# A change to a kernel

A Trainium2 kernel in raw Bass. Each change is traced through the code before it is run; then its result is given, and at the end why.

## The inputs

From the reference program:

~~~python
kernel_name = 'mk_macaron_d1_jaxref_r8_10ee32'
_drawn_inputs = setup_inputs
def setup_inputs(seed: int=0):
    np.random.seed(seed)
    _w = jnp.asarray
    def _L0_attn_setup():
        import jax, jax.numpy as jnp
        import numpy as np
        HEADS = 16
        DIM_HEAD = 64
        B, T, C = (4, 256, 128)
        def apply_rope(x):
            d = x.shape[-1]
            seq_len = x.shape[1]
            inv_freq = 1.0 / 10000.0 ** (jnp.arange(0, d, 2, dtype=jnp.float32) / d)
            pos = jnp.arange(seq_len, dtype=jnp.float32)
            ang = pos[:, None] * inv_freq[None, :]
            sin = jnp.sin(ang)[None]
            cos = jnp.cos(ang)[None]
            x1, x2 = (x[..., 0::2], x[..., 1::2])
            rot = jnp.stack([x1 * cos - x2 * sin, x1 * sin + x2 * cos], axis=-1)
            return rot.reshape(x.shape)
        key = jax.random.key(seed)
        ks = jax.random.split(key, 6)
        inner = HEADS * DIM_HEAD
        w = 0.02
        return {'x': jax.random.normal(ks[0], (B, T, C), dtype=jnp.float32), 'Wq': jax.random.normal(ks[1], (C, inner), dtype=jnp.float32) * w, 'Wk': jax.random.normal(ks[2], (C, inner), dtype=jnp.float32) * w, 'Wv': jax.random.normal(ks[3], (C, inner), dtype=jnp.float32) * w, 'Wo': jax.random.normal(ks[4], (inner, C), dtype=jnp.float32) * w, 'bo': jnp.zeros((C,), dtype=jnp.float32)}
    _L0_attn_in = _L0_attn_setup()
    def _L0_ffn_setup():
        import jax, jax.numpy as jnp
        import numpy as np
        B, S, D = (4, 256, 128)
        E, F = (8, 512)
        key = jax.random.key(seed)
        ks = jax.random.split(key, 5)
        x = jax.random.normal(ks[0], (B, S, D), dtype=jnp.float32)
        switch_w = jax.random.normal(ks[1], (D, E), dtype=jnp.float32) * D ** (-0.5)
        switch_b = jnp.zeros((E,), dtype=jnp.float32)
        w1 = jax.random.normal(ks[2], (E, D, F), dtype=jnp.float32) * D ** (-0.5)
        b1 = jnp.zeros((E, F), dtype=jnp.float32)
        w2 = jax.random.normal(ks[3], (E, F, D), dtype=jnp.float32) * F ** (-0.5)
        b2 = jnp.zeros((E, D), dtype=jnp.float32)
        return {'x': x, 'switch_w': switch_w, 'switch_b': switch_b, 'w1': w1, 'b1': b1, 'w2': w2, 'b2': b2}
    _L0_ffn_in = _L0_ffn_setup()
    _d = {'L0_attn_x': _L0_attn_in['x'], 'L0_attn_Wq': _L0_attn_in['Wq'], 'L0_attn_Wk': _L0_attn_in['Wk'], 'L0_attn_Wv': _L0_attn_in['Wv'], 'L0_attn_Wo': _L0_attn_in['Wo'], 'L0_attn_bo': _L0_attn_in['bo'], 'L0_ffn_switch_w': _L0_ffn_in['switch_w'], 'L0_ffn_switch_b': _L0_ffn_in['switch_b'], 'L0_ffn_w1': _L0_ffn_in['w1'], 'L0_ffn_b1': _L0_ffn_in['b1'], 'L0_ffn_w2': _L0_ffn_in['w2'], 'L0_ffn_b2': _L0_ffn_in['b2']}
    _x0 = _d['L0_attn_x']
    _d['L0_attn_x'] = jax.random.normal(jax.random.fold_in(jax.random.key(seed), 1), (8, 512, 128), dtype=_x0.dtype)
    del _x0
    return _d
def setup_inputs(seed=0):
    import zlib
    import numpy as np
    out = dict(_drawn_inputs(seed))
    spreads = {'L0_attn_bo': (0.0, 0.1),
     'L0_ffn_switch_b': (0.0, 0.1),
     'L0_ffn_b1': (0.0, 0.297),
     'L0_ffn_b2': (0.0, 0.1)}
    factors = {'L0_attn_Wq': 8.0, 'L0_attn_Wk': 8.0, 'L0_attn_Wv': 3.143, 'L0_attn_Wo': 2.935}
    for name, (base, spread) in spreads.items():
        noise = np.random.default_rng([zlib.crc32(name.encode()), seed]).standard_normal(out[name].shape)
        drawn = base * np.exp(spread * noise) if base else spread * noise
        out[name] = jnp.asarray(drawn.astype(out[name].dtype))
    for name, factor in factors.items():
        out[name] = (out[name] * factor).astype(out[name].dtype)
    return out
~~~

## The kernel

This version passes the check below. Parts that the changes do not touch are left out, as marked.

~~~python
from contextlib import ExitStack
import numpy as np
import concourse.bass as bass
from concourse import mybir
B, T, D = 8, 512, 128
TILE = 128
NJ = T // TILE
N = B * T
HEADS, DH = 16, 64
PAIRS = HEADS // 2
EX, F = 8, 512
FC = F // 128
# ... lines 13 to 17 left out
XN, XX, GATE, TOK, ROW = 0, D, 2 * D, 2 * D + 1, 2 * D + 2
NOWHERE = 1 << 20
NPL = B
NRAW = 4
# ... lines 22 to 25 left out
SUPER = [[(3, 0, 4)], [(0, 0, 1), (2, 128, 3)], [(1, 0, 2)]]
NG = 2 * len(SUPER)
def macaron_kernel(nc, x, wq, wk, wv, wo, bo, sw, sb_, w1, b1, w2, b2,
                   c_ident, c_mask, c_upper, c_rope, c_small, c_slots, out):
    f32, f32r, bf16, i32 = mybir.dt.float32, mybir.dt.float32r, mybir.dt.bfloat16, mybir.dt.int32
    ALU, ACT, AX = mybir.AluOpType, mybir.ActivationFunctionType, mybir.AxisListType
    ds = bass.ds
    ctx = ExitStack()
    with ctx:
        def sb(name, shape, dt=f32):
            return ctx.enter_context(nc.sbuf_tensor(name, shape, dt))
        def sem(name):
            return ctx.enter_context(nc.semaphore(name))
        region = nc.dram_tensor("routed_rows", [ROWS, ROW], f32).ap()
        x1 = nc.dram_tensor("x_after_ffn1", [N, D], f32).ap()
# ... lines 41 to 47 left out
        small = sb("small", [128, 2, NJ, EX])
# ... lines 49 to 60 left out
        raw = [sb(f"raw{i}", [128, 512]) for i in range(NRAW)]
        bias_hl = sb("bias_hl", [128, 2, 40], f32r)
        bias_raw = sb("bias_raw", [128, 40])
        PL = [sb(f"payload{i}", [128, NJ, ROW]) for i in range(NPL)]
# ... lines 65 to 67 left out
        var = sb("var", [128, B, NJ])
        rstd = sb("rstd", [128, B, NJ])
        mhalf = sb("mhalf", [128, B, NJ])
        xT = sb("xT", [128, T])
# ... lines 72 to 77 left out
        first = sb("first", [128, NJ])
# ... lines 79 to 83 left out
        rk = sb("rk", [128, NJ, EX])
        posf = sb("posf", [128, NJ])
        pos = [sb(f"pos{i}", [128, NJ], i32) for i in range(NPL)]
        cnt = sb("cnt", [1, EX])
        tiles_e = sb("tiles_e", [1, EX])
        tri = sb("tri", [1, EX, EX])
        ends = sb("ends", [1, EX])
        skip = sb("skip", [1, EX])
        sl_e = sb("sl_e", [1, SLOTS])
        sl_r = sb("sl_r", [1, SLOTS])
# ... lines 94 to 118 stand in the diff
        GT = [PT[0][:, :], PT[1][:, :], cosq[:, :], sink[:, :]]
# ... lines 120 to 125 stand in the diff
        prep, bias_hi, bias_in, bias_ld, bf_ld, w2_ld = [sem(n) for n in (
            "prep", "bias_high", "biases_loaded", "bias_rows", "bf16_consts_loaded", "w2_loaded")]
# ... lines 128 to 135 stand in the diff
            "xT", "xsplit", "hidden", "gelu", "hiddenT", "hiddenT_out", "y", "out")]
        l_var, l_rstd, l_xn, l_t, l_hi, l_lo = [sem("ln_" + n) for n in (
# ... lines 138 to 145 stand in the diff
            if not isinstance(v, int) or v > 0:
                e.wait_ge(s, v)
        def wait_here(e, s, v):
            wait(e, s, v)
            e.sem_inc(tick, 1)
        def all_meet(e, k):
# ... lines 152 to 154 left out
        for w, dst, k in ((wq, wqk, 0), (wk, wqk, 2), (wv, wvs, 0)):
# ... lines 156 to 159 left out
        def xrows(src, b):
            return src.rearrange("(b j p) d -> b p j d", p=TILE, j=NJ)[ds(b, 1)].rearrange("o p j d -> p (o j) d")
        for_router, for_attention = (r_var, r_rstd, r_xn), (l_var, l_rstd, l_xn)
        def pool_rstd(e, m, use, at=0, to=1):
            e.wait_ge(use[0], m + 1)
            nc.gpsimd.tensor_tensor(rstd[:, at:to, :], var[:, at:to, :], mhalf[:, at:to, :], ALU.pow).then_inc(use[1], 1)
        def dve_stats(par, at=0):
# ... lines 167 to 171 left out
        def dve_var(use, at=0, to=1):
            nc.vector.drain()
            nc.vector.tensor_scalar(var[:, at:to, :], mv[:, at:to, :, 1], EPS, None, ALU.add).then_inc(use[0], 1)
        def dve_norm(e, m, par, use, at=0):
            wait(e, use[1], m + 1)
            for j in range(NJ):
                last = nc.vector.tensor_scalar(PL[par][:, j, XN:XN + D], PL[par][:, j, XX:XX + D],
                                               mv[:, at, j, 0:1], rstd[:, at, j:j + 1], ALU.subtract, ALU.mult)
            last.then_inc(use[2], 1)
        def pe_norm_T(par, bankT, done):
            for j in range(NJ):
                last = nc.tensor.transpose(bankT[:, 128 * j:128 * j + 128], PL[par][:, j, XN:XN + D], ident[:, :])
            last.then_inc(done, 1)
# ... lines 185 to 188 left out
        def pe_logits(e, n, bankL):
            e.wait_ge(r_xt, n + 1)
            for j in range(NJ):
                last = nc.tensor.matmul(bankL[:, EX * j:EX * j + EX], xT[:, 128 * j:128 * j + 128], swt[:, :],
                                        start=True, stop=True)
            last.then_inc(r_lg, 1)
        def dve_route(e, n, bankL):
            V_ = nc.vector
            e.wait_ge(r_lg, n + 1)
            V_.tensor_tensor(lg[:, :, :], bankL[:, 0:NJ * EX].rearrange("p (j e) -> p j e", j=NJ), sbias[:, :, :], ALU.add)
            V_.drain()
            V_.tensor_reduce(lmax[:, :], lg[:, :, :], AX.X, ALU.max)
            V_.drain()
            top = lmax[:, :].unsqueeze(2).broadcast_to([128, NJ, EX])
            V_.tensor_tensor(ldiff[:, :, :], lg[:, :, :], top, ALU.subtract).then_inc(r_d, 1)
            V_.tensor_tensor(eq[:, :, :], lg[:, :, :], top, ALU.is_equal)
            V_.drain()
            V_.tensor_tensor(eq[:, :, :], eq[:, :, :], small[:, 0], ALU.mult)
            V_.drain()
            V_.tensor_reduce(first[:, :], eq[:, :, :], AX.X, ALU.max)
            V_.drain()
            V_.tensor_tensor(oh[:, :, :], small[:, 0], first[:, :].unsqueeze(2).broadcast_to([128, NJ, EX]), ALU.is_equal)
            V_.drain()
            V_.tensor_copy(ohb[:, :, :], oh[:, :, :])
            V_.tensor_copy(cumb[:, :], cum[:, :]).then_inc(r_oh, 1)
        def act_exp(e, n):
            e.wait_ge(r_d, n + 1)
            nc.scalar.activation(lexp[:, :, :], ldiff[:, :, :], ACT.Exp).then_inc(r_ex, 1)
        def pe_rank(e, n, bankR):
            e.wait_ge(r_oh, n + 1)
            R = bankR[:, 0:NJ * EX]
            nc.tensor.matmul(R, onesb[:, :], cumb[:, :].unsqueeze(1).broadcast_to([128, NJ, EX]), start=True, stop=False)
            for j in range(NJ - 1):
                nc.tensor.matmul(bankR[:, EX * (j + 1):NJ * EX], onesb[:, :],
                                 ohb[:, j:j + 1, :].broadcast_to([128, NJ - 1 - j, EX]), start=False, stop=False)
            nc.tensor.matmul(R, upperb[:, :], ohb[:, :, :], start=False, stop=True).then_inc(r_rk, 1)
# ... lines 225 to 232 stand in the diff
            V_.tensor_tensor(cum[:, :], cum[:, :], ohsum[:, :], ALU.add)
            V_.drain()
            V_.tensor_reduce(posf[:, :], rk[:, :, :], AX.X, ALU.add)
            e.wait_ge(r_ex, n + 1)
            V_.tensor_reduce(lsum[:, :], lexp[:, :, :], AX.X, ALU.add)
            V_.drain()
            V_.reciprocal(lsum[:, :], lsum[:, :])
            V_.tensor_copy(PL[par][:, :, TOK:TOK + 1].bitcast(i32).rearrange("p j o -> p (j o)"), tokens[:, ds(b * NJ, NJ)])
            V_.drain()
            V_.tensor_scalar(PL[par][:, :, GATE], lsum[:, :], 0.5, None, ALU.mult)
            V_.tensor_copy(pos[par][:, :], posf[:, :]).then_inc(r_pos, 1)
        def pool_scatter(e, n, par):
            wait_here(e, r_pos, n + 1)
            for j in range(NJ):
                nc.gpsimd.indirect_dma_start(region, bass.IndirectOffsetOnAxis(ap=pos[par][:, j:j + 1], axis=0),
                                             PL[par][:, j, :], None).then_inc(r_sc[par], 16)
        def pe_counts(e, k):
            e.wait_ge(r_cnt, 2 * k + 1)
            nc.tensor.matmul(bY[:, 0:EX], onesb[:, :], cumb[:, :], start=True, stop=True).then_inc(r_cnt, 1)
        def dve_table(e, k):
# ... lines 253 to 258 left out
            V_.tensor_copy(cumb[:, :], cum[:, :]).then_inc(r_cnt, 1)
            e.wait_ge(r_cnt, 2 * k + 2)
# ... lines 261 to 316 left out
        def experts_pe(e, k):
# ... lines 318 to 331 left out
            def hidden_T(j, s):
                e.wait_ge(e_g, J + j + 1)
                wait(e, e_ge, J + j - 1)
                for c in range(FC):
                    last = nc.tensor.transpose(bT[s % 2][:, 128 * c:128 * c + 128], G[s % 4][:, 128 * c:128 * c + 128],
# ... lines 337 to 363 left out
        def experts_dve(e, k):
# ... lines 365 to 371 left out
            def last(j, s):
# ... lines 373 to 376 left out
                nc.vector.scalar_tensor_tensor(OUT[s % 4], bY[:, 0:D], XS[s][:, GATE:GATE + 1], XS[s][:, XX:XX + D],
                                               ALU.mult, ALU.add).then_inc(e_o, 1)
# ... lines 379 to 385 left out
        def experts_act(e, k, high=None):
            J = k * SLOTS
            def step(j, s):
                if high and isinstance(j, int) and 1 <= j <= NCH - EX:
                    high(EX + j - 1)
                if tile_at(j):
                    e.wait_ge(e_h, J + j + 1)
                    wait(e, e_gt, J + j - 3)
                    nc.scalar.activation(G[s % 4], bS[s % 2][:, :], ACT.Gelu_apprx_tanh).then_inc(e_g, 1)
                if tile_at(j - 1):
                    t = (s - 1) % RING
                    e.wait_ge(e_gt, J + j)
                    wait(e, e_y, J + j - 4)
                    nc.scalar.activation(GT[t % 4], bT[t % 2][:, :], ACT.Copy).then_inc(e_ge, 1)
            stepped(nc.scalar, step, 1)
        def experts_pool(e, k, dst, low=None):
            def step(j, s):
                if low and isinstance(j, int) and j < NCH - EX:
                    low(EX + j)
                wait_here(e, e_o, k * SLOTS + j + 1)
                nc.gpsimd.indirect_dma_start(
                    dst, bass.IndirectOffsetOnAxis(ap=out_tok[s % 4][:, :], axis=0), OUT[s % 4], None,
                    bounds_check=N - 1, oob_is_err=False).then_inc(e_sc[s % 4], 16)
# ... lines 409 to 415 stand in the diff
                with e.Fori(1, PAIRS // 2) as k:
                    for s in range(2):
                        body(b, k * 2 + s, s, False)
            with e.Fori(1, B) as b:
                for s in range(2):
                    body(b, s, s, True)
                with e.Fori(1, PAIRS // 2) as k:
                    for s in range(2):
# ... lines 424 to 433 stand in the diff
            nc.tensor.matmul(bJ[:, :], W[:, o, :], xTb[:, 1, :], start=False, stop=False)
            nc.tensor.matmul(bJ[:, :], W[:, o + 1, :], xTb[:, 0, :], start=False, stop=True)\
                .then_inc(s_pq if which == "q" else s_pk, 1)
        def pe_proj_v(pair):
            hi, lo = wvs[:, 0, ds(pair * 128, 128)], wvs[:, 1, ds(pair * 128, 128)]
            for j in range(NJ):
                o_, c = bJ[:, 128 * j:128 * j + 128], slice(128 * j, 128 * j + 128)
                nc.tensor.matmul(o_, xTb[:, 0, c], hi, start=True, stop=False)
                nc.tensor.matmul(o_, xTb[:, 0, c], lo, start=False, stop=False)
                last = nc.tensor.matmul(o_, xTb[:, 1, c], hi, start=False, stop=True)
            last.then_inc(s_pv, 1)
# ... lines 445 to 458 stand in the diff
        def pe_PT(e, i, g):
            G_ = i * NG + g
            e.wait_ge(s_exp, G_ + 1)
            wait(e, s_pt, G_ - 1)
            w = sum(nb for _, _, nb in SUPER[g % 3])
            for c in range(w):
                last = nc.tensor.transpose(bT[g % 2][:, 128 * c:128 * c + 128], P[g % 3][:, 128 * c:128 * c + 128], ident[:, :])
            last.then_inc(s_T, 1)
        def pe_AV(e, i, par, g):
            G_ = i * NG + g
            e.wait_ge(s_pt, G_ + 1)
            if g == 0:
                e.wait_ge(s_vr, i + 1)
                wait(e, s_norm, i)
            hh = g // 3
            for qt, c0, nb in SUPER[g % 3]:
                u = 4 * hh + qt
                for kb in range(nb):
                    last = nc.tensor.matmul(bO[:, DH * u:DH * u + DH], PT[g % 2][:, c0 + 128 * kb:c0 + 128 * kb + 128],
                                            V[par][:, kb, DH * hh:DH * hh + DH], start=(kb == 0), stop=(kb == nb - 1))
            last.then_inc(s_av, 1)
        def pe_OT(e, i, par):
            e.wait_ge(s_norm, i + 1)
            for j in range(NJ):
                last = nc.tensor.transpose(bJ[:, 128 * j:128 * j + 128], O[par][:, j, :, :].rearrange("p h d -> p (h d)"), ident[:, :])
            last.then_inc(s_ot, 1)
        def pe_Wo(e, i, pair, batch, final):
            e.wait_ge(s_ote, i + 1)
            first_ = isinstance(pair, int) and pair == 0
            if first_:
                wait(e, s_x2, batch)
            for j in range(NJ):
                last = nc.tensor.matmul(bY[:, 128 * j:128 * j + 128], OT[:, 128 * j:128 * j + 128],
                                        wos[:, ds(pair, 1), :].rearrange("p o d -> p (o d)"),
                                        start=(first_ and j == 0), stop=final, skip_group_check=True)
            last.then_inc(s_wo, 1)
        def pe_prepare(e, m):
            e.wait_ge(l_xn, m + 1)
            pe_norm_T(1, bJ, l_t)
        def pe_attention(e):
            def body(b, p, s, peeled):
                i = idx(b, p)
                n = i + 1
                par, npar = s, 1 - s
                first = isinstance(b, int) and peeled and s == 0
# ... lines 504 to 579 stand in the diff
                u = 4 * (g // 3) + qt
                last = nc.vector.tensor_reduce(nmax[par][:, u:u + 1], bS[g % 3][:, c0:c0 + 128 * nb], AX.X, ALU.max, negate=True)
            last.then_inc(s_max, 1)
        swap = [c ^ 1 for c in range(32)]
        def dve_rope(e, n, which):
            done, free, read, parts = (s_pq, s_qt, s_qr, s_qv) if which == "q" else (s_pk, s_kt, s_kr, s_kv)
            C_, S_, o = (cosq, sinq, 0) if which == "q" else (cosk, sink, 2)
            e.wait_ge(done, n + 1)
            wait(e, free, n)
            nc.vector.tensor_tensor(C_[:, :], bJ[:, :], rope[:, o, :], ALU.mult)
# ... lines 590 to 595 stand in the diff
            x_ = PL[0][:, :, XX:XX + D]
            nc.vector.tensor_tensor(x_, bY[:, :].rearrange("p (j d) -> p j d", j=NJ), x_, ALU.add).then_inc(s_x2, 1)
            nc.vector.drain()
            dve_stats(0)
            dve_var(for_router)
        def dve_low(e, m):
            e.wait_ge(l_hi, m + 1)
            nc.vector.tensor_tensor(xTn[:, 1, :], bJ[:, :], xTn[:, 0, :], ALU.subtract).then_inc(l_lo, 1)
        def dve_attention(e):
            def norm(i, par):
                e.wait_ge(s_av, i * NG + NG)
                nc.vector.reciprocal(rinv[:, :], rsum[par][:, :])
                nc.vector.drain()
                nc.vector.tensor_tensor(O[par][:, :, :, :].rearrange("p j h d -> p h j d"),
                                        bO[:, :].rearrange("p (h j d) -> p h j d", h=2, j=NJ),
                                        rinv[:, :].rearrange("p (h j) -> p h j", h=2).unsqueeze(3).broadcast_to([128, 2, NJ, DH]),
                                        ALU.mult).then_inc(s_norm, 1)
            def body(b, p, s, peeled):
                i = idx(b, p)
                n = i + 1
                par, npar = s, 1 - s
# ... lines 617 to 660 stand in the diff
                e.wait_ge(s_max, G_ + 1)
                wait(e, s_T, G_ - 2)
                for qt, c0, nb in SUPER[g % 3]:
                    u = 4 * (g // 3) + qt
                    last = nc.scalar.activation(P[g % 3][:, c0:c0 + 128 * nb], bS[g % 3][:, c0:c0 + 128 * nb], ACT.Exp,
                                                bias=nmax[par][:, u:u + 1], accum_out=rsum[par][:, u:u + 1])
                last.then_inc(s_exp, 1)
            def pt_out(i, g):
                G_ = i * NG + g
                e.wait_ge(s_T, G_ + 1)
                wait(e, s_av, G_ - 1)
                w = 128 * sum(nb for _, _, nb in SUPER[g % 3])
                nc.scalar.activation(PT[g % 2][:, 0:w], bT[g % 2][:, 0:w], ACT.Copy).then_inc(s_pt, 1)
            def v_out(n, par):
                e.wait_ge(s_pv, n + 1)
                wait(e, s_av, (n - 1) * NG)
                nc.scalar.activation(V[par][:, :, :], bJ[:, :].rearrange("p (j d) -> p j d", j=NJ), ACT.Copy).then_inc(s_vr, 1)
            def ot_out(i):
                e.wait_ge(s_ot, i + 1)
                wait(e, s_wo, i)
                nc.scalar.activation(OT[:, :], bJ[:, :], ACT.Copy).then_inc(s_ote, 1)
            def high_(m):
# ... lines 683 to 723 stand in the diff
                    last = nc.gpsimd.tensor_tensor(PL[0][:, j, XX:XX + D], PL[0][:, j, XX:XX + D], bo_bc[:, :], ALU.add)
                last.then_inc(s_bo, 1)
# ... lines 726 to 750 stand in the diff
                wait_here(e, l_lo, m + 1)
                e.dma_start(xTb[:, :, :].bitcast(f32), xTn[:, :, :].bitcast(f32)).then_inc(xb_ld, 16)
# ... lines 753 to 777 stand in the diff
            def tokens_in(b):
                sp.dma_start(PL[b][:, :, XX:XX + D], xrows(x, b)).then_inc(x_ld[b], 16)
            tokens_in(0)
            sp.dma_start(ident[:], c_ident).then_inc(c_ld, 16)
            tokens_in(1)
            sp.dma_start(swt[:], sw).then_inc(c_ld, 16)
            tokens_in(2)
            sp.dma_start(small[:], c_small).then_inc(c_ld, 16)
# ... lines 786 to 789 left out
            for dst, src in ((slot_c, c_slots), (bo_bc, bo.rearrange("(o d) -> o d", o=1).broadcast_to([128, D])),
                             (rope, c_rope)):
                sp.dma_start(dst[:], src).then_inc(c_ld2, 16)
# ... lines 793 to 805 left out
        def _(act):
            act.dma_start(bias_raw[:, 0:32], b1.rearrange("e (a c) -> (e a) c", c=32)).then_inc(bias_in, 16)
            act.dma_start(bias_raw[:, 32:40], b2.rearrange("e (a c) -> (e a) c", c=8)).then_inc(bias_in, 16)
            for c in range(NRAW):
                act.dma_start(raw[c][:, :], chunks[c][0]).then_inc(raw_ld[c], 16)
# ... lines 811 to 838 left out
        def _(pool):
# ... lines 840 to 872 left out
        def _(dve):
# ... lines 874 to 907 left out
        def _(pe):
# ... lines 909 to 936 left out
def _constants():
# ... lines 938 to 946 left out
    small = np.zeros((128, 2, NJ, EX), f)
# ... lines 948 to 977 left out
~~~

## The check

Each version is built for the chip and then run in the instruction-level simulator with its race detector on. The run must end, and the outputs must be finite and agree with the reference within bounds. A version can fail by a data race, a semaphore race, a deadlock, NaN or inf, wrong values, a read of memory that it has not written, or a refusal by the build. The simulator fills memory that was never written with NaN and refuses most reads of bytes that still belong to an earlier tile.

## Change 1, to the kernel above

~~~diff
--- before.py
+++ after.py
@@ -94,25 +94,25 @@
         slot_expert = sb("slot_expert", [1, SLOTS], i32)
         slot_row = sb("slot_row", [1, SLOTS], i32)
         pad_row = sb("pad_row", [1, EX], i32)
-        QT = [sb(f"qT{i}", [128, T]) for i in range(2)]
-        KT = [sb(f"kT{i}", [128, T]) for i in range(2)]
-        cosq, sinq, cosk, sink = [sb(n, [128, T]) for n in ("x_cosq", "x_sinq", "x_cosk", "x_sink")]
+        QL = sb("q_low", [128, T], f32r)
+        QD = [sb(f"q_stack{i}", [128, 2, T], f32r) for i in range(2)]
+        KD = [sb(f"k_stack{i}", [128, 2, 2, T], f32r) for i in range(2)]
+        spare = [PL[i][:, :, :].rearrange("p j c -> p (j c)")[:, 512 * h:512 * h + 512] for i in range(2, NPL) for h in range(2)]
+        cosq, sinq, cosk, sink = spare[0:4]
+        RQ, RK = spare[11], raw[0][:, :]
         P = [sb(f"P{i}", [128, 512]) for i in range(3)]
         ge, ge2 = [P[i][0:1, 0:SLOTS * EX].rearrange("p (s e) -> p s e", e=EX) for i in range(2)]
         cmp32 = P[2][0:1, 0:EX * 32].rearrange("p (e s) -> p e s", s=32)
-        PT = [sb(f"PT{i}", [128, 512]) for i in range(2)]
-        V = [sb(f"V{i}", [128, NJ, 128]) for i in range(2)]
-        O = [sb(f"O{i}", [128, NJ, 2, DH]) for i in range(2)]
-        OT = sb("OT", [128, T])
+        PT, flatV, flatO, OT = spare[4:6], spare[6:8], spare[8:10], spare[10]
+        V = [t.rearrange("p (j d) -> p j d", j=NJ) for t in flatV]
+        O = [t.rearrange("p (j h d) -> p j h d", j=NJ, h=2) for t in flatO]
         WS = [sb(f"WS{i}", [128, 4, 128], f32r) for i in range(2)]
         xTb = sb("xTb", [128, 2, T], f32r)
         xTn = sb("xTn", [128, 2, T], f32r)
         nmax = [sb(f"nmax{i}", [128, 8]) for i in range(2)]
         rsum = [sb(f"rsum{i}", [128, 8]) for i in range(2)]
         rinv = sb("rinv", [128, 8])
-        flatV = [t[:, :, :].rearrange("p j d -> p (j d)") for t in V]
-        flatO = [t[:, :, :, :].rearrange("p j h d -> p (j h d)") for t in O]
-        XS = [t[:, 0:ROW] for t in (*QT, *KT, sinq, cosk, *flatV)]
+        XS = [t[:, 0:ROW] for t in (RQ, xT, sinq, cosk, *flatV)] + [sb("rows6", [128, ROW])[:, :], sb("rows7", [128, ROW])[:, :]]
         XH = [sb(f"xh{i}", [128, 128], f32r) for i in range(2)]
         XL = [sb(f"xl{i}", [128, 128], f32r) for i in range(2)]
         G = [P[0][:, :], P[1][:, :], P[2][:, :], flatO[0]]
@@ -120,6 +120,7 @@
         OUT = [OT[:, 128 * i:128 * i + 128] for i in range(4)]
         out_tok = [sb(f"out_tok{i}", [128, 1], i32) for i in range(4)]
         bank = [ctx.enter_context(nc.psum_tensor(f"bank{i}", [128, 512], f32)) for i in range(8)]
+        bLG, bRK = bank[2][:, 256:512], bank[2][:, 384:512]
         bS, bT, bJ, bO, bY = bank[0:3], bank[3:5], bank[5], bank[6], bank[7]
         c_ld, c_ld2, raw_hi, raw_lo = [sem(n) for n in ("consts_loaded", "late_consts_loaded", "raw_high", "raw_low")]
         raw_ld = [sem(f"raw_loaded{i}") for i in range(NRAW)]
@@ -128,8 +129,8 @@
         spare_st = sem("spare_rows_stored")
         x_ld = [sem(f"x_loaded{i}") for i in range(NPL)]
         r_sc = [sem(f"rows_scattered{i}") for i in range(NPL)]
-        r_var, r_rstd, r_xn, r_t, r_xt, r_lg, r_d, r_ex, r_oh, r_rk, r_rkr, r_pos, r_cnt, r_prow, r_tab, r_pad = [sem("router_" + n) for n in (
-            "var", "rstd", "normed", "transposed", "xT", "logits", "diff", "exp", "onehot", "rank", "rank_read", "pos", "counts", "pad_rows", "table", "padded")]
+        r_var, r_rstd, r_xn, r_t, r_xt, r_lg, r_d, r_ex, r_oh, r_rk, r_pos, r_cnt, r_prow, r_tab, r_pad = [sem("router_" + n) for n in (
+            "var", "rstd", "normed", "transposed", "xT", "logits", "diff", "exp", "onehot", "rank", "pos", "counts", "pad_rows", "table", "padded")]
         e_ld = [sem(f"tile_loaded{i}") for i in range(RING)]
         e_sc = [sem(f"tile_scattered{i}") for i in range(4)]
         e_tx, e_xs, e_h, e_g, e_gt, e_ge, e_y, e_o = [sem("expert_" + n) for n in (
@@ -138,8 +139,9 @@
             "var", "rstd", "normed", "transposed", "high", "low")]
         ws_ld = [sem("ws_loaded0"), sem("ws_loaded1")]
         xb_ld, tick, phase = sem("xTb_loaded"), sem("tick"), sem("phase")
-        s_pq, s_pk, s_pv, s_qr, s_kr, s_vr, s_qv, s_kv, s_qt, s_kt = [sem("a_" + n) for n in (
-            "proj_q", "proj_k", "proj_v", "q_read", "k_read", "v_read", "q_parts", "k_parts", "q_roped", "k_roped")]
+        s_pq, s_pk, s_pv, s_qr, s_kr, s_vr, s_qv, s_kv, s_qt, s_kt, s_qh, s_kh, s_ql, s_kl = [sem("a_" + n) for n in (
+            "proj_q", "proj_k", "proj_v", "q_read", "k_read", "v_read", "q_parts", "k_parts", "q_roped", "k_roped", "q_high", "k_high", "q_low", "k_low")]
+        qk_ld = [sem("qk_stacked0"), sem("qk_stacked1")]
         s_S, s_max, s_exp, s_T, s_pt, s_av, s_norm, s_ot, s_ote, s_wo, s_x2, s_bo = [sem("a_" + n) for n in (
             "scores", "max", "exp", "PT", "PT_out", "AV", "norm", "OT", "OT_out", "wo", "x2", "bo")]
         def wait(e, s, v):
@@ -225,8 +227,7 @@
         def dve_position(e, n, b, par, bankR):
             V_ = nc.vector
             e.wait_ge(r_rk, n + 1)
-            V_.tensor_tensor(rk[:, :, :], bankR[:, 0:NJ * EX].rearrange("p (j e) -> p j e", j=NJ), small[:, 1], ALU.add)\
-                .then_inc(r_rkr, 1)
+            V_.tensor_tensor(rk[:, :, :], bankR[:, 0:NJ * EX].rearrange("p (j e) -> p j e", j=NJ), small[:, 1], ALU.add)
             V_.tensor_reduce(ohsum[:, :], oh[:, :, :].rearrange("p j e -> p e j"), AX.X, ALU.add)
             V_.drain()
             V_.tensor_tensor(rk[:, :, :], rk[:, :, :], oh[:, :, :], ALU.mult)
@@ -409,7 +410,7 @@
             stepped(nc.gpsimd, step, 0)
             for s in range(4):
                 e.wait_ge(e_sc[s], 16 * (SLOTS // 4) * (k + 1))
-        def attention(e, body, middle=None):
+        def attention(e, body):
             for b in range(1):
                 for s in range(2):
                     body(b, s, s, True)
@@ -424,10 +425,11 @@
                         body(b, k * 2 + s, s, False)
         def idx(b, p):
             return b * PAIRS + p
+        def stacked(n, par):
+            return (n - par) * 32 + 64
         def pe_proj(e, n, which, par, xbatch):
-            if which == "q":
+            if which == "k":
                 e.wait_ge(ws_ld[par], (n - par) * 8 + 16)
-                e.wait_ge(xb_ld, (xbatch + 1) * 16)
             o = 0 if which == "q" else 2
             W = WS[par]
             nc.tensor.matmul(bJ[:, :], W[:, o, :], xTb[:, 0, :], start=True, stop=False)
@@ -445,14 +447,14 @@
         def pe_scores(e, i, par, g):
             G_ = i * NG + g
             if g == 0:
-                e.wait_ge(s_qt, i + 1)
-                e.wait_ge(s_kt, i + 1)
+                e.wait_ge(qk_ld[par], stacked(i, par))
             wait(e, s_exp, G_ - 2)
-            h = slice(64 * (g // 3), 64 * (g // 3) + 64)
+            h = g // 3
             S = bS[g % 3]
             for qt, c0, nb in SUPER[g % 3]:
-                nc.tensor.matmul(S[:, c0:c0 + 128 * nb], QT[par][h, 128 * qt:128 * qt + 128], KT[par][h, 0:128 * nb],
-                                 start=True, stop=False)
+                for part in range(2):
+                    nc.tensor.matmul(S[:, c0:c0 + 128 * nb], QD[par][:, h, 128 * qt:128 * qt + 128],
+                                     KD[par][:, h, part, 0:128 * nb], start=(part == 0), stop=False)
                 last = nc.tensor.matmul(S[:, c0 + 128 * (nb - 1):c0 + 128 * nb], identb[:, :], maskb[:, :],
                                         start=False, stop=True)
             last.then_inc(s_S, 1)
@@ -504,76 +506,76 @@
                 router = peeled and s == 1 and not isinstance(b, int)
                 pe_scores(e, i, par, 2)
                 pe_PT(e, i, 0)
-                if peeled and s == 1:
-                    e.wait_ge(l_lo, b + 2)
-                elif first:
-                    e.wait_ge(s_vr, 1)
-                else:
-                    e.wait_ge(s_ote, i - 1)
-                pe_proj(e, n, "q", npar, b + (p + 1) // PAIRS)
+                e.wait_ge(s_qr, n + 1)
+                pe_proj_v((p + 1) % PAIRS)
                 pe_scores(e, i, par, 3)
                 pe_PT(e, i, 1)
                 pe_AV(e, i, par, 0)
-                e.wait_ge(s_qr, n + 1)
-                pe_proj(e, n, "k", npar, None)
                 pe_scores(e, i, par, 4)
+                e.wait_ge(s_vr, n + 1)
+                if not first:
+                    pe_OT(e, i - 1, npar)
                 pe_PT(e, i, 2)
                 pe_AV(e, i, par, 1)
-                e.wait_ge(s_kr, n + 1)
-                pe_proj_v((p + 1) % PAIRS)
                 pe_scores(e, i, par, 5)
-                if not first:
-                    e.wait_ge(s_vr, n + 1)
-                    pe_OT(e, i - 1, npar)
                 pe_PT(e, i, 3)
-                pe_AV(e, i, par, 2)
-                if router:
-                    e.wait_ge(r_xn, b + 8)
-                    e.wait_ge(s_ote, i)
-                    pe_norm_T(0, bJ, r_t)
-                pe_scores(e, n, npar, 0)
-                pe_PT(e, i, 4)
-                pe_AV(e, i, par, 3)
-                if router:
-                    pe_logits(e, b + 7, bJ)
-                if peeled and s == 0:
-                    if not first:
-                        e.wait_ge(s_ote, i)
-                    else:
-                        e.wait_ge(s_vr, n + 1)
-                    pe_prepare(e, b + 1)
-                pe_scores(e, n, npar, 1)
-                pe_PT(e, i, 5)
-                pe_AV(e, i, par, 4)
                 if not first:
                     if peeled and s == 0:
                         pe_Wo(e, i - 1, PAIRS - 1, b, True)
                     else:
                         pe_Wo(e, i - 1, 0 if peeled else p - 1, b, False)
+                if peeled and s == 0:
+                    pe_prepare(e, b + 1)
+                if router:
+                    e.wait_ge(r_xn, b + 8)
+                    pe_norm_T(0, bJ, r_t)
+                pe_AV(e, i, par, 2)
+                if not peeled:
+                    e.wait_ge(s_ote, i)
+                    pe_proj(e, n + 1, "k", par, b + (p + 2) // PAIRS)
+                pe_scores(e, n, npar, 0)
+                pe_PT(e, i, 4)
+                if router:
+                    pe_logits(e, b + 7, bLG)
+                pe_AV(e, i, par, 3)
+                if peeled and s == 0:
+                    e.wait_ge(l_lo, b + 2)
+                if peeled:
+                    pe_proj(e, n + 1, "k", par, b + (p + 2) // PAIRS)
+                else:
+                    e.wait_ge(s_kr, n + 2)
+                    pe_proj(e, n + 1, "q", par, None)
+                pe_scores(e, n, npar, 1)
+                pe_PT(e, i, 5)
+                pe_AV(e, i, par, 4)
+                if peeled:
+                    e.wait_ge(s_kr, n + 2)
+                    pe_proj(e, n + 1, "q", par, None)
                 pe_AV(e, i, par, 5)
                 if router:
-                    pe_rank(e, b + 7, bJ)
-                    wait_here(e, r_rkr, b + 8)
+                    pe_rank(e, b + 7, bRK)
             pe_prepare(e, 0)
             e.wait_ge(l_lo, 1)
-            pe_proj(e, 0, "q", 0, 0)
+            pe_proj(e, 0, "k", 0, 0)
+            e.wait_ge(s_kr, 1)
+            pe_proj(e, 0, "q", 0, None)
             e.wait_ge(s_qr, 1)
-            pe_proj(e, 0, "k", 0, None)
-            e.wait_ge(s_kr, 1)
             pe_proj_v(0)
+            e.wait_ge(s_vr, 1)
+            pe_proj(e, 1, "k", 1, 0)
+            e.wait_ge(s_kr, 2)
+            pe_proj(e, 1, "q", 1, None)
             pe_scores(e, 0, 0, 0)
             pe_scores(e, 0, 0, 1)
             attention(nc.tensor, body)
             i = B * PAIRS - 1
-            e.wait_ge(s_ote, i)
+            e.wait_ge(s_qr, i + 3)
             pe_OT(e, i, 1)
             pe_Wo(e, i, PAIRS - 1, B, True)
             e.wait_ge(r_xn, 8 + B)
-            e.wait_ge(s_ote, i + 1)
             pe_norm_T(0, bJ, r_t)
-            pe_logits(e, B + 7, bJ)
-            e.wait_ge(r_oh, B + 8)
-            pe_rank(e, B + 7, bJ)
+            pe_logits(e, B + 7, bLG)
+            pe_rank(e, B + 7, bRK)
         def dve_max(e, i, par, g):
             e.wait_ge(s_S, i * NG + g + 1)
             for qt, c0, nb in SUPER[g % 3]:
@@ -590,6 +592,20 @@
             nc.vector.stream_shuffle(S_[:, :], bJ[:, :], mask=swap).then_inc(read, 1)
             e.wait_ge(read, n + 1)
             nc.vector.tensor_tensor(S_[:, :], S_[:, :], rope[:, o + 1, :], ALU.mult).then_inc(parts, 1)
+        def halves():
+            return ((0, slice(0, DH), slice(DH, 128)), (1, slice(DH, 128), slice(0, DH)))
+        def dve_k_low(e, n, par):
+            e.wait_ge(s_kh, n + 1)
+            for h, own, _ in halves():
+                last = nc.vector.tensor_tensor(KD[par][own, h, 1, :], RK[own, :], KD[par][own, h, 0, :], ALU.subtract)
+            last.then_inc(s_kl, 1)
+        def dve_q_low(e, n, par):
+            e.wait_ge(s_qh, n + 1)
+            if not isinstance(n, int) or n > 0:
+                e.wait_ge(qk_ld[1 - par], stacked(n - 1, 1 - par))
+            for h, own, _ in halves():
+                last = nc.vector.tensor_tensor(QL[own, :], RQ[own, :], QD[par][own, h, :], ALU.subtract)
+            last.then_inc(s_ql, 1)
         def dve_x2(e, b1_):
             e.wait_ge(s_wo, b1_ * PAIRS)
             e.wait_ge(s_bo, b1_)
@@ -617,44 +633,53 @@
                 prepare = peeled and s == 0
                 router = peeled and s == 1 and not isinstance(b, int)
                 dve_max(e, i, par, 2)
-                dve_rope(e, n, "q")
+                dve_k_low(e, n, npar)
+                if router:
+                    dve_x2(e, b)
                 dve_max(e, i, par, 3)
-                dve_rope(e, n, "k")
+                dve_q_low(e, n, npar)
                 if prepare:
                     e.wait_ge(x_ld[1], (b + 3) * 16)
                     dve_stats(1)
                     dve_var(for_attention)
-                if router:
-                    dve_x2(e, b)
                 dve_max(e, i, par, 4)
                 if prepare:
                     dve_norm(e, b + 1, 1, for_attention)
                 if router:
                     dve_norm(e, b + LN_AFTER, 0, for_router)
                 dve_max(e, i, par, 5)
-                dve_max(e, n, npar, 0)
                 if prepare:
                     dve_low(e, b + 1)
+                if not peeled:
+                    dve_rope(e, n + 1, "k")
+                dve_max(e, n, npar, 0)
+                dve_rope(e, n + 1, "k" if peeled else "q")
                 dve_max(e, n, npar, 1)
                 if router:
-                    dve_route(e, b + 7, bJ)
+                    dve_route(e, b + 7, bLG)
+                if peeled:
+                    dve_rope(e, n + 1, "q")
                 norm(i, par)
                 if router:
-                    dve_position(e, b + 7, b - 1, 0, bJ)
+                    dve_position(e, b + 7, b - 1, 0, bRK)
             e.wait_ge(x_ld[1], 32)
             dve_stats(1)
             dve_var(for_attention)
             dve_norm(e, 0, 1, for_attention)
             dve_low(e, 0)
+            dve_rope(e, 0, "k")
             dve_rope(e, 0, "q")
-            dve_rope(e, 0, "k")
+            dve_k_low(e, 0, 0)
+            dve_q_low(e, 0, 0)
+            dve_rope(e, 1, "k")
+            dve_rope(e, 1, "q")
             dve_max(e, 0, 0, 0)
             dve_max(e, 0, 0, 1)
             attention(nc.vector, body)
             dve_x2(e, B)
             dve_norm(e, B + LN_AFTER, 0, for_router)
-            dve_route(e, B + 7, bJ)
-            dve_position(e, B + 7, B - 1, 0, bJ)
+            dve_route(e, B + 7, bLG)
+            dve_position(e, B + 7, B - 1, 0, bRK)
         def act_attention(e):
             def exps(i, par, g):
                 G_ = i * NG + g
@@ -683,41 +708,53 @@
                 e.wait_ge(l_t, m + 1)
                 wait(e, xb_ld, m * 16)
                 nc.scalar.activation(xTn[:, 0, :], bJ[:, :], ACT.Copy).then_inc(l_hi, 1)
+            def stack_high(n, par, which):
+                ready, done, R, dst = (s_qt, s_qh, RQ, QD[par]) if which == "q" else (s_kt, s_kh, RK, KD[par][:, :, 0, :])
+                e.wait_ge(ready, n + 1)
+                wait(e, s_S, (n - 1) * NG)
+                for h, own, _ in halves():
+                    last = nc.scalar.activation(dst[own, h, :], R[own, :], ACT.Copy)
+                last.then_inc(done, 1)
             def body(b, p, s, peeled):
                 i = idx(b, p)
                 n = i + 1
                 par, npar = s, 1 - s
                 first = isinstance(b, int) and peeled and s == 0
                 router = peeled and s == 1 and not isinstance(b, int)
+                stack_high(n, npar, "k")
                 for g in range(NG):
                     if g < NG - 1:
                         exps(i, par, g + 1)
                     else:
                         exps(n, npar, 0)
-                    if g == 4 and router:
+                    pt_out(i, g)
+                    if g == 0:
+                        stack_high(n, npar, "q")
+                        v_out(n, npar)
+                    if g == 1 and not first:
+                        ot_out(i - 1)
+                    if g == 3 and peeled and s == 0:
+                        high_(b + 1)
+                    if g == 3 and router:
                         act_xT(e, b + 7, bJ)
-                    pt_out(i, g)
-                    if g == 2:
-                        v_out(n, npar)
-                    if g == 3 and not first:
-                        ot_out(i - 1)
-                    if g == 4 and peeled and s == 0:
-                        high_(b + 1)
                 if router:
                     act_exp(e, b + 7)
             high_(0)
+            stack_high(0, 0, "k")
             v_out(0, 0)
+            stack_high(0, 0, "q")
             exps(0, 0, 0)
             attention(nc.scalar, body)
             ot_out(B * PAIRS - 1)
             act_xT(e, B + 7, bJ)
             act_exp(e, B + 7)
         def pool_attention(e):
-            def add(n, par, which):
-                parts, done, dst, C_, S_ = (s_qv, s_qt, QT, cosq, sinq) if which == "q" else (s_kv, s_kt, KT, cosk, sink)
+            def add(n, which):
+                parts, done, R, read, C_, S_ = (s_qv, s_qt, RQ, s_ql, cosq, sinq) if which == "q" else \
+                    (s_kv, s_kt, RK, s_kl, cosk, sink)
                 e.wait_ge(parts, n + 1)
-                wait(e, s_S, (n - 1) * NG)
-                nc.gpsimd.tensor_tensor(dst[par][:, :], C_[:, :], S_[:, :], ALU.add).then_inc(done, 1)
+                wait(e, read, n)
+                nc.gpsimd.tensor_tensor(R[:, :], C_[:, :], S_[:, :], ALU.add).then_inc(done, 1)
             def bias(b):
                 e.wait_ge(x_ld[0], (b + 2) * 16)
                 for j in range(NJ):
@@ -726,25 +763,28 @@
             def body(b, p, s, peeled):
                 i = idx(b, p)
                 router = peeled and s == 1 and not isinstance(b, int)
-                add(i + 1, 1 - s, "q")
-                add(i + 1, 1 - s, "k")
                 if peeled and s == 0:
                     pool_rstd(e, b + 1, for_attention)
                     if not isinstance(b, int):
                         bias(b - 1)
                 if router:
                     pool_rstd(e, b + LN_AFTER, for_router)
+                add(i + 2, "k")
+                add(i + 2, "q")
+                if router:
                     pool_scatter(e, b + 7, 0)
             pool_rstd(e, 0, for_attention)
-            add(0, 0, "q")
-            add(0, 0, "k")
+            add(0, "k")
+            add(0, "q")
+            add(1, "k")
+            add(1, "q")
             attention(nc.gpsimd, body)
             bias(B - 1)
             pool_rstd(e, B + LN_AFTER, for_router)
             pool_scatter(e, B + 7, 0)
         def sp_attention(e):
             def load_w(n, par, pair):
-                wait_here(e, s_pk, n - 1)
+                wait_here(e, s_pq, n - 1)
                 e.dma_start(WS[par][:, :, :].bitcast(f32), wqk[:, :, ds(pair * 128, 128)].bitcast(f32)).then_inc(ws_ld[par], 16)
             def next_x(m):
                 wait_here(e, s_pv, m * PAIRS)
@@ -753,25 +793,46 @@
             def tokens_of(m, batch):
                 wait_here(e, l_t, m)
                 e.dma_start(PL[1][:, :, XX:XX + D], xrows(x1, batch)).then_inc(x_ld[1], 16)
+            def residual(b):
+                wait_here(e, r_sc[0], (b + 1) * 64)
+                e.dma_start(PL[0][:, :, XX:XX + D], xrows(x1, b)).then_inc(x_ld[0], 16)
+            def stack_k(n, par):
+                wait_here(e, s_kl, n + 1)
+                for h, own, other in halves():
+                    e.dma_start(KD[par][other, h, :, :].bitcast(f32), KD[par][own, h, :, :].bitcast(f32)).then_inc(qk_ld[par], 16)
+            def stack_q(n, par):
+                wait_here(e, s_ql, n + 1)
+                for h, own, other in halves():
+                    e.dma_start(QD[par][other, h, :].bitcast(f32), QL[own, :].bitcast(f32)).then_inc(qk_ld[par], 16)
+            def body(b, p, s, middle=None):
+                i = idx(b, p)
+                stack_k(i + 1, 1 - s)
+                if middle:
+                    middle()
+                stack_q(i + 1, 1 - s)
+                load_w(i + 3, 1 - s, (p + 3) % PAIRS)
+            def batch(b):
+                tokens_of(b + 1, (b + 1) % B)
+                if not isinstance(b, int):
+                    residual(b - 1)
+                for s in range(2):
+                    body(b, s, s)
+                with nc.sync.Fori(1, PAIRS // 2 - 1) as k:
+                    for s in range(2):
+                        body(b, k * 2 + s, s)
+                body(b, PAIRS - 2, 0, lambda: next_x(b + 1))
+                body(b, PAIRS - 1, 1)
             tokens_of(0, 0)
             load_w(0, 0, 0)
             load_w(1, 1, 1)
             next_x(0)
-            def residual(b):
-                wait_here(e, r_sc[0], (b + 1) * 64)
-                e.dma_start(PL[0][:, :, XX:XX + D], xrows(x1, b)).then_inc(x_ld[0], 16)
-            def batch(b):
-                tokens_of(b + 1, (b + 1) % B)
-                with nc.sync.Fori(0, PAIRS // 2 - 1) as k:
-                    for s in range(2):
-                        load_w(idx(b, k * 2 + s + 2), s, k * 2 + s + 2)
-                residual(b)
-                for s in range(2):
-                    load_w(idx(b, PAIRS + s), s, s)
-                next_x(b + 1)
+            stack_k(0, 0)
+            stack_q(0, 0)
+            load_w(2, 0, 2)
             batch(0)
             with nc.sync.Fori(1, B) as b:
                 batch(b)
+            residual(B - 1)
         block = ctx.enter_context(nc.Block())
         @block.sync
         def _(sp):
~~~

### Trace

1. Hunks in order.
 - Buffers: `QT`, `KT` and the private `cosq`..`OT` tiles go. `QL`, `QD`, `KD` (f32r) arrive. Scratch becomes twelve 512-column views of `PL[2..7]`; `RQ`=`spare[11]`, `RK`=`raw[0]`; `XS` is rebuilt with `rows6`, `rows7`.
 - PSUM: `bLG`, `bRK` are columns 256.. and 384.. of bank 2.
 - Semaphores: `r_rkr` goes; `s_qh/kh/ql/kl` and `qk_ld[2]` arrive. `dve_position` loses one increment.
 - `attention` loses `middle`; `stacked` is added.
 - `pe_proj`: the `ws_ld` wait moves from q to k, and the `xb_ld` wait goes.
 - `pe_scores`: reads `QD`/`KD`, waits `qk_ld`.
 - PE body, prologue and tail: k then q, projected one pair further ahead; router in bank 2.
 - DVE: `dve_k_low`, `dve_q_low`, new order. ACT: `stack_high`, new order. Pool: `add` into `RQ`/`RK`.
 - SP: `load_w` waits `s_pq`; stacking DMAs; `batch` rewritten.

2. Does the space or the view arithmetic fail? New: `QL` 2 KiB, `QD` 8 KiB, `KD` 16 KiB and about 2 KiB of rows. Gone: `QT`+`KT` 8, four rope tiles 8, `PT` 4, `V` 4, `O` 4, `OT` 2 KiB. The total falls. A payload has 4 × 258 = 1032 columns per partition, so halves 0:512 and 512:1024 fit. Six payloads times two give indices 0..11, and 11 is the highest used.

3. Do the stacking counts agree? For each n, `stack_k` posts two DMAs of 16 and `stack_q` two more, 64 in all on `qk_ld[n % 2]`. `stacked(n, par)` gives 64 for n=0 and n=1, 128 for n=2 and n=3, and 63·... for n=127 (par 1) 126·32+64 = 4096 = 64 visits × 64. The full count is awaited, so landing is proved. This closes.

4. Can a new semaphore cycle arise at the start? SP: `tokens_of(0, 0)`, two weight loads, `next_x(0)`, `stack_k(0, 0)`. The last needs `s_kl` 1, from `dve_k_low`, which needs `s_kh` from ACT `stack_high(0, 0, "k")`, which needs `s_kt` from Pool `add(0, "k")`, which needs `s_kv` from DVE `dve_rope(e, 0, "k")`, which needs `s_pk` from PE. PE needs `l_lo` 1 and `ws_ld[0]` 16, both served earlier. No cycle here. `load_w(2, 0, 2)` needs `s_pq` 1, from PE's first q. It closes.

5. Is an old `KD` half overwritten while in use? `stack_high` waits `s_S >= (n-1)*NG`, so the scores of n-2 are finished, and those scores had waited for the stacking DMAs of n-2. `QL` is shared by both parities: `dve_q_low` waits `qk_ld[1 - par]` at `stacked(n - 1, 1 - par)`, so the DMA reads of `QL` are done. `RQ` is protected by `wait(e, read, n)` on `s_ql`, which follows ACT's high read through `s_qh`. Closed.

6. Who orders the writing of `xTb` before PE reads it? The writer is the SP queue in `next_x`: `wait_here(e, l_lo, m + 1)`, then `e.dma_start(xTb[:, :, :].bitcast(f32), ...).then_inc(xb_ld, 16)`. The reader is `nc.tensor.matmul(bJ[:, :], W[:, o, :], xTb[:, 0, :], ...)` in `pe_proj`. Before the change, `e.wait_ge(xb_ld, (xbatch + 1) * 16)` stood between them. It is deleted, and `xbatch` is now unused.

7. Does another wait carry the same order? First trip: PE does `pe_prepare(e, 0)`, waits `l_lo` 1, then `pe_proj(e, 0, "k", 0, 0)` waits `ws_ld[0] >= 16`. `l_lo` is incremented by DVE when `xTn[:, 1]` is written, which is the very event that lets SP issue the `xTb` DMA. `ws_ld[0]` belongs to `load_w(0, 0, 0)`, issued before `next_x(0)`. So after `l_lo` reaches 1, the matmul and the DMA are both free to run. The Trainium skill puts a DMA's fixed cost near 2 µs and says that the completion semaphore is the ordering available. The matmul reads `xTb` while the write is pending.

8. Middle trip, is it the same? At i=6 (b=0, p=6, not peeled), PE waits `s_ote` 6 and projects k for n+1=8, batch 1. SP's `next_x(1)` waits `s_pv >= 8`, supplied by `pe_proj_v(7)` in this same body, and then rewrites `xTb`. `ws_ld[0]` for n=8 needs 80, from `load_w(8)` issued in body i=5, ahead of `next_x(1)`. The `qk_ld` wait of `pe_scores(e, n, npar, 0)` comes after the projection. Nothing orders read and write here either.

9. Might ACT's wait help? `high_` does `wait(e, xb_ld, m * 16)`, which for m=0 is no wait, and for m=1 waits for the first load before `xTn` is overwritten. That wait protects `xTn`; it comes long after the first projection of PE. The race is therefore certain.

10. Bank 2 sharing: do `pe_logits` into `bLG` and ACT's exponentials meet? `pe_scores(e, i, par, 5)` fills bank 2, columns 0..255. `pe_logits` comes after `pe_PT(e, i, 4)`, which waits `s_exp >= 6i+5`, the exponential of group 4. Its own wait is `r_xt`, raised by ACT `act_xT` at g=3, before ACT's `exps(i, par, 5)` at g=4. So ACT can read bank 2 while PE writes its columns 256 and up. The skill's PSUM page says disjoint columns of one bank and quadrant still collide. This is a second hazard, possible, and only from b=1.

11. Other places: `V`, `OT` and `PT` views keep their `s_av`, `s_wo` and `s_pt` waits. The expert-phase reuse of `PL[2..7]` against the router's scatters lies in left-out lines and is not judged.

12. Ranking: the lost `xb_ld` wait is met first, in the first projection of attention, on every schedule. The early read could also fetch NaN from unwritten bytes, but the access pair itself, a DMA write and a PE read of `xTb` with no order, is what a race detector reports. The bank 2 overlap is of the same class and comes later. The forecast is a data race.

Verdict before the run: it fails with a data race (chance of passing: 4 in 100).

### Result

The version read memory that it had not written, or went out of bounds.

~~~text
RuntimeError: Attempt to read data for sbuf tensor xTb (id: 89) accessed memory that's uninitialized
~~~

## Trying a fix

Steps 6 to 8 already found this: `xTb` is read in `pe_proj(e, 0, "k", 0, 0)`, while the write of `next_x(0)` is still pending. The message's uninitialized `xTb` is that first read; its `id: 89` is only the tensor's number. The k projection must regain the `xb_ld` wait.

~~~diff
--- before.py
+++ after.py
@@ -431,4 +431,5 @@
             if which == "k":
                 e.wait_ge(ws_ld[par], (n - par) * 8 + 16)
+                e.wait_ge(xb_ld, (xbatch + 1) * 16)
             o = 0 if which == "q" else 2
             W = WS[par]
~~~

Each k projection now waits for the full count of its batch, and q and v follow it on PE. `next_x(b + 1)` needs only `s_pv` and `l_lo` counts reached before the blocked projection, so no cycle forms; the last wait is 144, nine loads of 16. Step 10's bank 2 overlap stays and could show if banks are judged whole. Left-out phase lines that reuse `PL[2..7]` are a smaller risk. Chance of passing: 77 in 100.

The patched version failed with a data race.

~~~text
PsumBankConflict: PSUM bank conflict (core 0): PE WRITE(bank2) and the earlier DVE READ(bank2) both use PSUM bank 2, partitions 0-31, and nothing orders them: the earlier instruction is DVE instruction #694 and engine PE is only synchronized with DVE instructions through #693. Two engines may not access one 2048-byte PSUM bank within the same 32-partition quadrant at the same time, reads included and whether or not their bytes overlap (here partitions 0-127 on DVE and 0-127 on PE): the bank is one single-ported RAM per partition and the hardware does not arbitrate. On trn2 the NEFF runs to completion and NRT reports TRAINIUM_NC_ERROR_TYPE_PSUM_COLLISION (NRT_EXEC_COMPLETED_WITH_ERR, code 1004), a colliding read can return corrupted data and a colliding Activation or DVE write is mostly dropped; measured for every pairing of a PE write, an Activation read or write and a DVE read or write in one block, clean across quadrants and across banks. Order the two with a semaphore wait, or put them on different banks. (neuron-cc's scheduler fences such pairs, in a pass concourse does not run; 
~~~

### A second try, on top of the first

The first fault is gone; step 10's bank 2 overlap now shows. The PE write is likely `pe_logits` into `bLG`: PE has waited on `r_xn`, raised by the last `dve_norm` instruction, and DVE's next is `dve_max(e, i, par, 5)`, which fits #693 and #694. `r_xt` and group 4's exponential order neither that read nor ACT's `exps(i, par, 5)`. Moving the router from `bJ` to bank 2 set it off. PE must wait for `s_exp` at `i * NG + NG`, which covers both readers. The same slip stands at the body's end: `dve_position` reads `bRK`, yet PE goes on to `pe_scores` of group 2, as the `r_rkr` wait was deleted. `r_pos` follows that read through drains, so PE waits for `b + 8` there. The message is cut after the neuron-cc remark.

~~~diff
--- before.py
+++ after.py
@@ -538,4 +538,5 @@
                 pe_PT(e, i, 4)
                 if router:
+                    e.wait_ge(s_exp, i * NG + NG)
                     pe_logits(e, b + 7, bLG)
                 pe_AV(e, i, par, 3)
@@ -556,4 +557,5 @@
                 if router:
                     pe_rank(e, b + 7, bRK)
+                    wait_here(e, r_pos, b + 8)
             pe_prepare(e, 0)
             e.wait_ge(l_lo, 1)
~~~

Group 5's exponential follows `dve_max` 5 and needs only scores 5, transpose 3 and `r_t`, all issued by PE before the new wait. `r_pos` needs `s_av`, `r_rk` and `r_ex`, none behind the second wait, so no cycle forms. `r_oh` already orders the route read before the rank write. The tail has waited for group 5 in its last `pe_PT`. Left-out phase changes and values after attention remain untested. Chance of passing: 80 in 100.

The patched version passed the check.

The pass confirms that both faults are gone in the simulator; the patched version was not run on a chip. The three waits cure them, though no run tested either bank 2 wait alone. `r_pos` comes after all of `dve_position`, so PE waits past the `bRK` read, longer than the bank rule asks. The forecasts say "only" twice too often: `next_x` in a batch also follows `stack_k`'s `s_kl`, and `pt_out(i, 3)` also needs `s_av` at `6i + 2`. No cycle follows.

## Why change 1 failed

Two rules decide. The Trainium skill's DMA page gives the first: only the full completion count shows that the data has landed. Before the change, q led on PE and carried the `xb_ld` wait, so k and v followed it. Now k leads and has to carry it.

The message of the first patch's run gives the second: two engines may not use one bank and quadrant at once, reads included, whichever columns they touch. Before the change the router's logits and ranks went to `bJ`, a bank that the softmax never reads, and `r_rkr` held PE until the ranks were read. In bank 2 they share with group 5's maximum and exponential, and with the next body's scores of group 2.

A chip would be harmed by the first fault too: the matmul would use whatever `xTb` held, and from batch 1 possibly the previous batch (not run). By that message, the second can return wrong data to the reader and can end the run with an error status.

The trace in hindsight. Steps 6 to 8 found the missing wait, and their counts hold: `xb_ld` gone, `s_pv` 8, `ws_ld[0]` 80. Step 12 went wrong: "what a race detector reports". It weighed the unwritten bytes and dismissed them, assuming without a check that the detector speaks first. Step 7 had already called the write "pending" at the read. `next_x(0)` is the first printed write to `xTb`, and the stated check refuses a read of unwritten memory, so at batch 0 the read can stop the run before the write exists as a second access.

Step 3 contains an unfinished term, "63·...", and its index 127 does not exist. With `B` and `PAIRS` both 8, i ends at 63 and n at 64. The last odd index is 63, at 62·32+64 = 2048, which is 32 visits of 64. The last even index is 64, at 2112, which is 33 visits. The counts still agree, as the step concludes.

Step 10 was right that bank 2 is a second hazard, and the run after the first patch stopped on that bank. It named ACT's exponential alone; the run reported a DVE read, which fits `dve_max` of group 5. It also missed the read of `bRK` in `dve_position`, left open when `r_rkr` went. The patched version orders all three reads.

To carry over. When projections are reordered and a DMA completion wait is dropped from the one that led, check that the new leader has it or that another wait carries the same order. If the unguarded read is of a buffer's very first load, and can run before that load is issued, forecast an unwritten read ahead of a race. When work moves to another PSUM bank, list every engine's use of that whole bank in the quadrants touched, not only of its columns.
